# A change to a kernel

A Trainium2 kernel in raw Bass. Each change is traced through the code before it is run; then its result is given, and at the end why.

## The inputs

From the reference program:

~~~python
kernel_name = 'mk_hybrid_d1_jaxref_r8_8713a9'
~~~

The reference program's inputs, by name, type and shape:

~~~text
L0_attn_a_x: float32 [8, 256, 128]
L0_attn_a_Wq: float32 [128, 128]
L0_attn_a_bq: float32 [128]
L0_attn_a_Wk: float32 [128, 128]
L0_attn_a_bk: float32 [128]
L0_attn_a_Wv: float32 [128, 128]
L0_attn_a_bv: float32 [128]
L0_attn_a_Wo: float32 [128, 128]
L0_attn_a_bo: float32 [128]
L0_attn_b_W_K: float32 [16, 64, 128]
L0_attn_b_W_Q: float32 [16, 64, 128]
L0_attn_b_W_V: float32 [16, 64, 128]
L0_attn_b_W_O: float32 [128, 1024]
L0_ffn_centroids: float32 [8, 128]
L0_ffn_ln_g: float32 [8, 128]
L0_ffn_ln_b: float32 [8, 128]
L0_ffn_w1: float32 [8, 512, 128]
L0_ffn_b1: float32 [8, 512]
L0_ffn_w2: float32 [8, 128, 512]
L0_ffn_b2: float32 [8, 128]
~~~

## The kernel

This version passes the check below. Parts that the changes do not touch are left out, as marked.

~~~python
from contextlib import ExitStack
import concourse.bass as bass
from concourse import mybir
F32 = mybir.dt.float32
BF16 = mybir.dt.bfloat16
I32 = mybir.dt.int32
ALU = mybir.AluOpType
ACT = mybir.ActivationFunctionType
AX = mybir.AxisListType
P = 128
NB = 8
L = 256
T = L // P
NT = NB * T
D = 128
EPS = 1e-5
HA = 16
# ... lines 18 to 34 left out
RELOAD = ((0, 1), (1, 4), (4, 6), (6, 8))
RING = 4
BLOCKS = 3
MASKED = -1e30
NE = 8
# ... lines 40 to 50 stand in the diff
XS_AT = WR * WP + XR * ROW + 2 * F
# ... lines 52 to 63 stand in the diff
    r = np.arange(P)
    c[:, C_ID:C_ID + P] = np.eye(P)
    c[:, C_BEFORE:C_BEFORE + P] = r[:, None] < r[None]
    c[:, C_CAUSAL:C_CAUSAL + P] = np.where(r[None] > r[:, None], MASKED, 0.0)
# ... lines 68 to 80 stand in the diff
    r = np.arange(P)
    to = np.zeros((P, 2, 2 * HA), np.float32)
# ... lines 83 to 88 left out
def view(tile, offset, dims, rows=P):
    step = tile[:].ap[0][0]
    return bass.AP(tile, offset, [[step, rows]] + [list(d) for d in dims])
class Own:
    def __init__(self, eng, sem, per):
        self.eng, self.sem, self.per, self.n = eng, sem, per, 0
# ... lines 95 to 97 left out
    def after(self, ins):
        self.n += 1
        assert self.n <= self.per
        ins.then_inc(self.sem, 1)
        self.eng.wait_ge(self.sem, self.base + self.n)
def need(eng, sem, n):
    if not isinstance(n, int) or n > 0:
        eng.wait_ge(sem, n)
def hybrid_layer(nc, x_in, w_a, wo_a, b_a, bo_a, w_b, wo_b, cent, w1, w2, b2, sel_in, const, out):
    ctx = ExitStack()
    with ctx:
        def sb(name, shape, dt=F32):
            return ctx.enter_context(nc.sbuf_tensor(name, shape, dt))
# ... lines 111 to 114 left out
        ps = ctx.enter_context(nc.psum_tensor("ps", [P, 8 * 512], F32))
        wide = ps
        bank = [ps[:, (5 + i) * 512:(6 + i) * 512] for i in range(3)]
        cst = sb("cst", [P, C_COLS])
        ident = cst[:, C_ID:C_ID + P]
# ... lines 120 to 143 left out
        wps = sb("wps", [P, NE * WP])
        wring = [pv[:, i * WP:(i + 1) * WP] for i in range(WR)]
        w2s = sb("w2s", [P, NE * FC * D])
# ... lines 147 to 153 stand in the diff
        rr = sb("rr", [P, 2 * NT])
        rv = sb("rv", [P, NT])
        var2 = sb("var2", [P, NT])
# ... lines 157 to 169 left out
        hsum = sb("hsum", [P, NG * NE], BF16)
        row_f = sb("row_f", [P, NT])
        row = sb("row", [P, NT], I32)
        over = sb("over", [P, NE * JMAX])
        total_s = sb("total_s", [P, NE])
# ... lines 175 to 192 stand in the diff
        ys = [pv[:, XS_AT + (2 + i) * P:XS_AT + (3 + i) * P] for i in range(YR)]
        dest = [sb(f"dest{i}", [P, 1], I32) for i in range(YR)]
        xs_dram = nc.dram_tensor("sorted_in", (NE * NTOK, ROW), F32, kind="Internal").ap()
        x_dram = nc.dram_tensor("after_ffn", (NTOK, D), F32, kind="Internal").ap()
# ... lines 197 to 207 left out
        (a_ve, a_rs, a_xn, a_xT, a_xTs, a_proj, a_qkv, a_p, a_s, a_lm, a_e, a_w, a_ex, a_pv, a_sum, a_y,
         a_x, a_vs, a_df, a_z) = sems("a_", "ve rs xn xT xTs proj qkv p s lm e w ex pv sum y x vs df z")
        in_f, in_b, in_r, filled, in_back = sems("", "in_f in_b in_r filled in_back")
        (n_ve, n_rs) = sems("n_", "ve rs")
        (f_ve, f_rs, f_cf, f_vh, f_res, f_vT, f_vTs, f_aff, f_oh, f_am, f_ea, f_al, f_rank, f_row, f_hs, f_total,
         f_tab, f_sent, f_tx, f_xs, f_h, f_ha, f_hv, f_y, f_ys) = sems(
            "f_", "ve rs cf vh res vT vTs aff oh am ea al rank row hs total tab sent tx xs h ha hv y ys")
        f_ld, f_wl = [sem(f"f_ld{i}") for i in range(XR)], [sem(f"f_wl{i}") for i in range(WR)]
        f_st = [sem(f"f_st{i}") for i in range(YR)]
        (b_w, b_xn, b_xT, b_xTs, b_j, b_qk, b_vp, b_v, b_s, b_mx, b_e, b_r, b_n, b_t, b_pa, b_pd, b_pv,
# ... lines 218 to 241 stand in the diff
            return n[0] * STEPS + n[1]
        def ok(n):
# ... lines 244 to 247 left out
        def group_at(n):
            return divmod(nth(n) - 2 * STEPS - 1, 2 * STEPS)
# ... lines 250 to 272 left out
        def _(sp):
            xv = x_in.rearrange("b (t p) d -> t p b d", p=P)
            xr = xres[:].rearrange("p (n d) -> p n d", d=D)
            def load_x(i):
                sp.dma_start(xr[:, 4 * i:4 * i + 4, :], xv[i // 2][:, i % 2 * 4:i % 2 * 4 + 4, :]).then_inc(in_x[i], 16)
            load_x(0)
            sp.dma_start(cst[:], const).then_inc(in_c, 16)
            load_x(1)
            sp.dma_start(wa[:], w_a).then_inc(in_a, 16)
            sp.dma_start(ba[:], b_a).then_inc(in_a, 16)
            load_x(2)
            load_x(3)
            sp.dma_start(bo_r[:], bo_a).then_inc(in_a, 16)
            sp.dma_start(sel[:], sel_in).then_inc(in_a, 16)
            sp.dma_start(woa[:], wo_a).then_inc(in_a, 16)
            for dst, src in ((cent_s, cent), (wps, w1), (w2s, w2)):
                sp.dma_start(dst[:], src).then_inc(in_f, 16)
            sp.dma_start(b2s[:], bass.AP(b2.tensor, 0, [[0, P], [1, NE * D]])).then_inc(in_f, 16)
            for dst, src in ((wb, w_b), (wob, wo_b)):
                sp.dma_start(dst[:], src).then_inc(in_b, 16)
# ... lines 293 to 328 stand in the diff
            nc.gpsimd.memset(view(kT, 0, [[W_A, NB], [1, P]]), 0.0)
            nc.gpsimd.memset(view(vT, 0, [[W_A, NB], [1, P]]), 0.0)
            nc.gpsimd.memset(zero[:], 0.0)
            nc.gpsimd.memset(ones_bf[:], 1.0).then_inc(zeroed, 1)
# ... lines 333 to 338 left out
            def add_up(r):
# ... lines 340 to 347 left out
                nc.gpsimd.tensor_tensor(view(sum2, r % RP * 4 * P, [[2 * P, 2], [1, 2 * P]]),
                                        view(sum4, 0, [[4 * P, 2], [1, 2 * P]]),
                                        view(sum4, 2 * P, [[4 * P, 2], [1, 2 * P]]), ALU.add).then_inc(a_sum, 1)
# ... lines 351 to 357 left out
            def dispatch(k, g, tiles=range(GT)):
                n = k * NG + g + 1
                pool.wait_ge(f_row, n)
                pool.wait_ge(f_vh, n)
                pool.wait_ge(f_res, n)
                pool.wait_ge(f_al, n)
                for i in tiles:
                    t = g * GT + i
# ... lines 366 to 374 stand in the diff
            pool.wait_ge(filled, 16)
            for g in range(NG):
# ... lines 377 to 384 stand in the diff
                nc.gpsimd.tensor_tensor(view(rstd, lo, [[NB, T], [1, n]]), view(veps, lo, [[NB, T], [1, n]]),
                                        view(mhalf, 0, [[n, T], [1, n]]), ALU.pow).then_inc(n_rs, 1)
# ... lines 387 to 395 left out
            def step(b, j):
# ... lines 397 to 399 left out
                    powers_b(j + 1)
# ... lines 401 to 420 stand in the diff
                act.wait_ge(a_xT, u + 1)
                need(act, a_proj, 3 * (u - 1))
                nc.scalar.copy(xnT[:, u % 2 * UL:(u % 2 + 1) * UL], bank[0]).then_inc(a_xTs, 1)
            def projected(u, i):
# ... lines 425 to 429 left out
                nc.scalar.activation(dst, view(wide, (6, 7, 4)[i] * 512, [[P, 4], [1, P]]), ACT.Identity,
                                     bias=ba[:, i:i + 1]).then_inc(a_qkv, 1)
# ... lines 432 to 437 left out
            def exps_a(t):
                act.wait_ge(a_lm, t + 1)
                e, n = t * SLOTS * P, rest(t) * P
                nc.scalar.activation(ex[:, e + n:e + n + P], smax[:, t * P:(t + 1) * P], ACT.Exp, scale=-ISCALE_A)
# ... lines 442 to 448 stand in the diff
            for u in range(NU):
# ... lines 450 to 457 left out
            def residual(k, g):
                n = k * NG + g + 1
                act.wait_ge(f_cf, n)
                for t in range(g * GT, (g + 1) * GT):
                    x = place_of(k, t) * D
                    last = nc.scalar.activation(pack[:, t * ROW + D:t * ROW + 2 * D], xres[:, x:x + D],
                                                ACT.Identity, bias=shift[:, t:t + 1], scale=plus[:, t:t + 1])
                last.then_inc(f_res, 1)
            def turned_v(k, g):
                n = k * NG + g
                act.wait_ge(f_vT, n + 1)
                need(act, f_aff, n)
                nc.scalar.copy(vTt[:], bank[k][:]).then_inc(f_vTs, 1)
            def exps(k, g):
# ... lines 472 to 504 stand in the diff
                    turned_v(0, g)
                if g > 0:
                    exps(0, g - 1)
            act.wait_ge(in_f, 4 * 16)
            ffn(0)
            def exp_b(n, x):
                act.wait_ge(b_mx, 2 * nth(n) + x + 1)
                for hh in range(2):
                    for t in range(T):
                        o, m = p_at(n, x, hh, t), m_at(n, x) + t * 2 + hh
                        c = (2 * x + hh) * 512 + t * P
                        last = nc.scalar.activation(pb[:, o:o + (t + 1) * P], wide[:, c:c + (t + 1) * P], ACT.Exp,
                                                    bias=nmax[:, m:m + 1], scale=-1.0, accum_out=psum[:, m:m + 1])
                last.then_inc(b_e, 1)
            def copy_p(n, x, hh):
# ... lines 520 to 522 left out
                nc.scalar.copy(pT[:, c:c + BLOCKS * P], bank[hh][:, 0:BLOCKS * P]).then_inc(b_pa, 1)
            def copy_v(n, i):
                act.wait_ge(b_vp, nth(n) + 3)
                c = (i % 2 * HB + i // 2 * 8) * DHB
                nc.scalar.copy(vb[:, c:c + 8 * DHB], bank[2][:]).then_inc(b_v, 1)
# ... lines 528 to 536 stand in the diff
                    copy_p(n, 1, 1)
                if some(bv) and j != 1 or some(b) and j == 1:
# ... lines 539 to 555 stand in the diff
            def turn_xn(u):
# ... lines 557 to 582 left out
            def total(t):
# ... lines 584 to 650 left out
            def turn_v(k, g):
                pe.wait_ge(f_vh, k * NG + g + 1)
                need(pe, f_vTs, k * NG + g)
                for i in range(GT):
                    t = g * GT + i
                    last = nc.tensor.transpose(bank[k][:, i * P:(i + 1) * P], pack[:, t * ROW:t * ROW + D], ident)
                last.then_inc(f_vT, 1)
            def affinity(k, g):
                pe.wait_ge(f_vTs, k * NG + g + 1)
                for i in range(GT):
                    c = aff_at[k][g] + i * NE
                    last = nc.tensor.matmul(wide[:, c:c + NE], vTt[:, i * P:(i + 1) * P], cent_s[:], start=True, stop=True)
                last.then_inc(f_aff, 1)
            def rank(k, g):
# ... lines 665 to 668 left out
                to, at = wide, rank_at[k][g]
                nc.tensor.matmul(to[:, at:at + GT * NE], before[:], onehot[:, c:c + GT * NE], start=True,
                                 stop=False, skip_group_check=True)
                for i in range(GT - 1):
# ... lines 673 to 731 stand in the diff
            for g in range(NG + 1):
# ... lines 733 to 781 left out
            def turn_p(n, x):
                pe.wait_ge(b_n, 2 * nth(n) + x + 1)
                for hh in (1, 0):
# ... lines 785 to 793 left out
                    else:
                        need(pe, b_pd, nth(n))
# ... lines 796 to 802 stand in the diff
                    for c in range(BLOCKS):
# ... lines 804 to 820 left out
            def step(b, j):
# ... lines 822 to 837 left out
                if 0 <= h < NG - 1 and d == 3:
                    pe.wait_ge(b_pa, 3 * nth(n) + 3)
                    turn_v(1, h)
# ... lines 841 to 862 stand in the diff
            def xtile(b, t):
                return xres[:, bass.ds((t * NB + b) * D, D)]
            def statistics(tiles, cols, done):
# ... lines 866 to 872 left out
                nc.vector.tensor_scalar(view(veps, lo, cols), view(mv, 2 * lo + 1, [[2 * d, n] for d, n in cols]), EPS,
                                        None, ALU.add).then_inc(done, 1)
# ... lines 875 to 994 left out
            def spread(g):
                lo = g * GT
                var = view(fmv, 2 * lo + 1, [[2, GT]])
                one, two = vv[:, 2 * lo:2 * lo + GT], vv[:, 2 * lo + GT:2 * lo + 2 * GT]
                fo.after(nc.vector.tensor_scalar(one, var, EPS, None, ALU.add))
                fo.after(nc.vector.reciprocal(rv[:, lo:lo + GT], one))
                fo.after(nc.vector.tensor_tensor(var2[:, lo:lo + GT], var, rv[:, lo:lo + GT], ALU.mult))
                nc.vector.tensor_scalar(two, var2[:, lo:lo + GT], EPS, None, ALU.add).then_inc(f_ve, 1)
# ... lines 1003 to 1018 left out
            def choose(k, g):
# ... lines 1020 to 1031 left out
            def count(k, g):
                lo = g * GT
                own = slice(lo, lo + GT)
                dve.wait_ge(f_oh, k * NG + g + 1)
                with nc.allow_low_precision(reason="counts of at most GT, exact in bfloat16"):
                    nc.vector.tensor_reduce(hsum[:, g * NE:(g + 1) * NE], view(onehot, lo * NE, [[1, NE], [NE, GT]]),
                                            AX.X, ALU.add).then_inc(f_hs, 1)
                fo.after(nc.vector.scalar_tensor_tensor(arg[:, own], amax[:, own], -1.0, root2[:, own],
                                                        ALU.mult, ALU.mult))
                nc.vector.tensor_scalar(arg[:, own], arg[:, own], 80.0, None, ALU.min).then_inc(f_am, 1)
            def place(k, g):
                lo = g * GT
                own = slice(lo, lo + GT)
                dve.wait_ge(f_rank, k * NG + g + 1)
                fo.after(nc.vector.tensor_tensor(experts_of(pick, lo, GT), view(wide, rank_at[k][g], [[NE, GT], [1, NE]]),
                                                 experts_of(onehot, lo, GT), ALU.mult))
                fo.after(nc.vector.tensor_reduce(row_f[:, own], experts_of(pick, lo, GT), AX.X, ALU.add))
                nc.vector.tensor_copy(row[:, own], row_f[:, own]).then_inc(f_row, 1)
# ... lines 1050 to 1126 stand in the diff
                means(0, g)
                spread(g)
            for g in range(NG + 2):
# ... lines 1130 to 1134 left out
                if 0 <= g - 1 < NG:
                    choose(0, g - 1)
# ... lines 1137 to 1142 stand in the diff
            nc.vector.tensor_scalar(wb[:, 0:HB * DHB], wb[:, 0:HB * DHB], float(DHB) ** -0.5, None,
                                    ALU.mult).then_inc(b_w, 1)
            def statistics_b(q):
                lo, hi = RELOAD[q]
# ... lines 1147 to 1188 left out
            def step(b, j):
# ... lines 1190 to 1223 left out
                if 0 <= h < NG - 1:
# ... lines 1225 to 1227 left out
                    if d == 1:
                        spread(h)
                    if d == 2:
# ... lines 1231 to 1239 stand in the diff
            dve.wait_ge(f_sent, NT * 16)
            nc.vector.tensor_copy(view(pack, 2 * D + 1, [[GT * ROW, NG], [2 * ROW, T], [ROW, 2]]),
                                  view(cst, C_TOKEN, [[2, NG], [NB, T], [1, 2]]))
# ... lines 1243 to 1254 stand in the diff
    import concourse.bacc as bacc
    from concourse.bass_utils import run_bass_kernel_spmd as run
# ... lines 1257 to 1282 left out
~~~

## The check

Each version is built for the chip and then run in the instruction-level simulator with its race detector on. The run must end, and the outputs must be finite and agree with the reference within bounds. A version can fail by a data race, a semaphore race, a deadlock, NaN or inf, wrong values, a read of memory that it has not written, or a refusal by the build. The simulator fills memory that was never written with NaN and refuses most reads of bytes that still belong to an earlier tile.

## Change 1, to the kernel above

~~~diff
--- before.py
+++ after.py
@@ -40,11 +40,18 @@
 F = 512
 FC = F // P
 NTOK = NB * L
-NSLOT = (NTOK + NE * (P - 1)) // P
-NDYN = NSLOT - NE
-JMAX = NTOK // P - 1
 GT = 4
 NG = NT // GT
+PASS = ((0, 1, 2, 3), (0, 1, 2), (3,))
+PTOK = tuple(len(g) * GT * P for g in PASS)
+NSLOT = tuple((n + NE * (P - 1)) // P for n in PTOK)
+NDYN = tuple(n - NE for n in NSLOT)
+S0 = (0, NSLOT[0], NSLOT[0] + NSLOT[1], sum(NSLOT))
+D0 = (0, NDYN[0], NDYN[0] + NDYN[1])
+START = (0, 0, PTOK[1])
+RUN = ((S0[0], S0[1]), (S0[1], S0[3]))
+NDMAX = max(NDYN)
+JMAX = NTOK // P - 1
 ROW = 2 * D + 2
 WP = F + FC + 2
 XR, WR, YR = 8, 4, 4
@@ -52,12 +59,12 @@
 SKIP = 4096.0
 C_ID, C_BEFORE, C_OPEN, C_CAUSAL, C_FIRST, C_UPTO = 0, 128, 256, 384, 512, 520
 C_SLOT = C_UPTO + NE * NE
-C_NEXT = C_SLOT + NDYN
-C_FULL = C_NEXT + NDYN
+C_NEXT = C_SLOT + NDMAX
+C_FULL = C_NEXT + NDMAX
 C_TOKEN = C_FULL + JMAX
 C_PART = C_TOKEN + NT
 C_REGION = C_PART + 1
-C_COLS = C_REGION + GT * NE
+C_COLS = C_REGION + 2 * GT * NE
 def constants():
     import numpy as np
     c = np.zeros((P, C_COLS), np.float32)
@@ -68,13 +75,14 @@
     c[:, C_FIRST:C_FIRST + NE] = NE - np.arange(NE)
     e = np.arange(NE)
     c[:, C_UPTO:C_UPTO + NE * NE] = (e[None] <= e[:, None]).astype(np.float32).reshape(-1)
-    c[:, C_SLOT:C_SLOT + NDYN] = np.arange(NDYN)
-    c[:, C_NEXT:C_NEXT + NDYN] = P * (1 + np.arange(NDYN))
+    c[:, C_SLOT:C_SLOT + NDMAX] = np.arange(NDMAX)
+    c[:, C_NEXT:C_NEXT + NDMAX] = P * (1 + np.arange(NDMAX))
     c[:, C_FULL:C_FULL + JMAX] = P * (1 + np.arange(JMAX))
     n = np.arange(NT)
     c[:, C_TOKEN:C_TOKEN + NT] = r[:, None] + P * (n // NB) + L * (n % NB)
     c[:, C_PART] = r
     c[:, C_REGION:C_REGION + GT * NE] = np.tile(NTOK * e, GT)
+    c[:, C_REGION + GT * NE:C_COLS] = np.tile(NTOK * e + START[2], GT)
     return c
 def selections():
     import numpy as np
@@ -147,7 +155,7 @@
         b2s = sb("b2s", [P, NE * D])
         before = sb("before", [P, P], BF16)
         ones_bf = sb("ones_bf", [P, P], BF16)
-        region = sb("region", [1, GT * NE], BF16)
+        region = sb("region", [1, 2 * GT * NE], BF16)
         zero = sb("zero", [P, 8 * ROW])
         fmv = sb("fmv", [P, NT * 2])
         vv = sb("vv", [P, 2 * NT])
@@ -175,18 +183,18 @@
         extra = sb("extra", [P, NE])
         upto = sb("upto", [P, NE * NE])
         end = sb("end", [P, NE])
-        past = sb("past", [P, NDYN * NE])
-        owner_f = sb("owner_f", [P, NDYN])
-        own_w2 = sb("own_w2", [P, NDYN], I32)
-        own_wp = sb("own_wp", [P, NDYN], I32)
+        past = sb("past", [P, NDMAX * NE])
+        owner_f = sb("owner_f", [P, NDMAX])
+        own_w2 = sb("own_w2", [P, NDMAX], I32)
+        own_wp = sb("own_wp", [P, NDMAX], I32)
         step_r = sb("step_r", [P, NE])
         step_v = sb("step_v", [P, NE])
-        past2 = sb("past2", [P, NDYN * NE])
-        first_f = sb("first_f", [P, NDYN])
-        first_r = sb("first_r", [P, NDYN], I32)
-        past3 = sb("past3", [P, NDYN * NE])
-        valid = sb("valid", [P, NDYN])
-        skip = sb("skip", [P, NSLOT])
+        past2 = sb("past2", [P, NDMAX * NE])
+        first_f = sb("first_f", [P, NDMAX])
+        first_r = sb("first_r", [P, NDMAX], I32)
+        past3 = sb("past3", [P, NDMAX * NE])
+        valid = sb("valid", [P, NDMAX])
+        skip = sb("skip", [P, S0[3]])
         xs = [pv[:, WR * WP + i * ROW:WR * WP + (i + 1) * ROW] for i in range(XR)]
         xsT = [pv[:, XS_AT + i * P:XS_AT + (i + 1) * P] for i in range(2)]
         hT = [pv[:, WR * WP + XR * ROW + i * F:WR * WP + XR * ROW + (i + 1) * F] for i in range(2)]
@@ -218,24 +226,40 @@
          b_z, b_o, b_x) = sems("b_", "w xn xT xTs j qk vp v s mx e r n t pa pd pv z o x")
         own_ln, own_sm, own_sum, own_f = sems("own_", "ln sm sum f")
         block = ctx.enter_context(nc.Block())
-        def loaded(tile, engine, limit):
+        def loaded(tile, n, engine, limit):
             return nc.values_load_multi_w_load_instructions(
-                tile[0:1, :], engines=[engine], min_val=0, max_val=limit,
+                tile[0:1, 0:n], engines=[engine], min_val=0, max_val=limit,
                 skip_runtime_bounds_check_because="clamped on the chip to this range")[1]
-        def landed(k, s, ring, total=NSLOT):
-            return 16 * (k * ((total - 1 - s % ring) // ring + 1) + s // ring)
-        def wait_all(eng, sem_list, k, total):
+        def slot(m):
+            q = sum(m >= S0[i] for i in (1, 2))
+            return q, m - S0[q]
+        def dyn(m):
+            q, s = slot(m)
+            return D0[q] + s - NE
+        def landed(i, ring):
+            return 16 * (i // ring)
+        def wait_all(eng, sem_list, total):
+            n = len(sem_list)
             for i, sm in enumerate(sem_list):
-                eng.wait_ge(sm, landed(k + 1, i, len(sem_list), total))
-        def w1_of(s):
-            return (wps, s * WP) if s < NE else (wring[(s - NE) % WR], 0)
+                eng.wait_ge(sm, 16 * ((total - 1 - i) // n + 1))
+        def w1_of(m):
+            s = slot(m)[1]
+            return (wps, s * WP) if s < NE else (wring[dyn(m) % WR], 0)
+        def depth(m):
+            return 2 if slot(m)[0] == 0 else 1
         jb = wide[:, 4 * 512:5 * 512]
         wb_ = [wide[:, i * 512:(i + 1) * 512] for i in range(5)]
-        aff_at = ((2 * 512, 6 * 512, 2 * 512, 6 * 512), (5 * 512, 5 * 512, 5 * 512, 2 * 512))
-        rank_at = ((7 * 512, 3 * 512, 7 * 512, 3 * 512), (5 * 512, 5 * 512, 5 * 512, 3 * 512))
-        total_at = 0
-        turned_ps = (bank[0], wb_[2])
-        hid_act, hid_dve = (bank[1], wb_[3]), (bank[2], wb_[4])
+        aff_at = ((2 * 512, 6 * 512, 2 * 512, 6 * 512), 4 * (5 * 512,))
+        rank_at = ((7 * 512, 3 * 512, 7 * 512, 3 * 512), 4 * (5 * 512,))
+        total_at = (0, 5 * 512 + 64, 5 * 512 + 64)
+        def turned_ps(m):
+            return (bank[0], wb_[2])[m % 2] if m < S0[1] else wb_[1]
+        def hid_act(m):
+            return ((bank[1], wb_[3]) if m < S0[1] else (wb_[2], wb_[3]))[m % 2]
+        def hid_dve(m):
+            return ((bank[2], wb_[4]) if m < S0[1] else (wb_[4], bank[2]))[m % 2]
+        def y_ps(m):
+            return wb_[m % 2 if m < S0[1] else 0][:, 0:D]
         def at(b, j):
             return (b + j // STEPS, j % STEPS)
         def nth(n):
@@ -293,36 +317,41 @@
             sp.wait_ge(zeroed, 1)
             sp.dma_start(xs_dram.rearrange("(p n r) d -> p n (r d)", p=P, r=8),
                          view(zero, 0, [[0, NE * NTOK // P // 8], [1, 8 * ROW]])).then_inc(filled, 16)
-            def slots(k):
-                def load(s):
-                    need(sp, f_ys, k * NSLOT + max(s - XR + 1, 0))
-                    src = xs_dram[s * NTOK:s * NTOK + P, :] if s < NE else xs_dram[bass.ds(at_r[s - NE], P), :]
-                    sp.dma_start(xs[s % XR][:], src).then_inc(f_ld[s % XR], 16)
+            def slots(q):
+                def load(m):
+                    s = m - S0[q]
+                    need(sp, f_ys, max(m - XR + 1, 0))
+                    src = xs_dram[s * NTOK + START[q]:s * NTOK + START[q] + P, :] if s < NE else \
+                        xs_dram[bass.ds(at_r[s - NE], P), :]
+                    sp.dma_start(xs[m % XR][:], src).then_inc(f_ld[m % XR], 16)
                 def load_w(d):
-                    need(sp, f_y, k * NSLOT + (NE + d - WR + 1 if d >= WR else 0))
-                    sp.dma_start(wring[d % WR][:], w1[:, bass.ds(at_w[d], WP)]).then_inc(f_wl[d % WR], 16)
-                sp.wait_ge(f_sent, (k + 1) * NT * 16)
-                for s in range(NE):
-                    load(s)
-                sp.wait_ge(f_tab, k + 1)
-                at_r = loaded(first_r, mybir.EngineType.SP, NE * NTOK - P)
-                at_w = loaded(own_wp, mybir.EngineType.SP, (NE - 1) * WP)
-                for d in range(WR):
+                    before = [m for m in range(S0[3]) if slot(m)[1] >= NE and dyn(m) == D0[q] + d - WR]
+                    need(sp, f_y, before[0] + 1 if before else 0)
+                    place = (D0[q] + d) % WR
+                    sp.dma_start(wring[place][:], w1[:, bass.ds(at_w[d], WP)]).then_inc(f_wl[place], 16)
+                sp.wait_ge(f_sent, (NT if q == 0 else 2 * NT - GT if q == 1 else 2 * NT) * 16)
+                for m in range(S0[q], S0[q] + NE):
+                    load(m)
+                sp.wait_ge(f_tab, q + 1)
+                at_r = loaded(first_r, NDYN[q], mybir.EngineType.SP, NE * NTOK - P)
+                at_w = loaded(own_wp, NDYN[q], mybir.EngineType.SP, (NE - 1) * WP)
+                for d in range(min(WR, NDYN[q])):
                     load_w(d)
-                for s in range(NE, NSLOT):
-                    load(s)
+                for s in range(NE, NSLOT[q]):
+                    load(S0[q] + s)
                     if s - NE >= WR + 3:
                         load_w(s - NE - 3)
-                for d in range(NDYN - 3, NDYN):
+                for d in range(max(NDYN[q] - 3, WR), NDYN[q]):
                     load_w(d)
             slots(0)
-            wait_all(sp, f_st, 0, NSLOT)
+            wait_all(sp, f_st, S0[1])
             bv = x_dram.rearrange("(b t p) d -> t p b d", p=P, t=T)
             for i, (lo, hi) in enumerate(RELOAD):
                 for t in range(T):
                     sp.dma_start(xr[:, t * NB + lo:t * NB + hi, :], bv[t][:, lo:hi, :]).then_inc(in_x[i], 16)
             slots(1)
-            wait_all(sp, f_st, 1, NSLOT)
+            slots(2)
+            wait_all(sp, f_st, S0[3])
         @block.gpsimd
         def _(pool):
             nc.gpsimd.memset(mhalf[:], -0.5)
@@ -366,9 +395,9 @@
                     nc.gpsimd.indirect_dma_start(
                         out=xs_dram, out_offset=bass.IndirectOffsetOnAxis(ap=row[:, t:t + 1], axis=0),
                         in_=pack[:, t * ROW:(t + 1) * ROW], in_offset=None).then_inc(f_sent, 16)
-            def give_back(k, s, place):
-                q = s % YR
-                pool.wait_ge(f_ys, k * NSLOT + s + 1)
+            def give_back(m, place):
+                q = m % YR
+                pool.wait_ge(f_ys, m + 1)
                 nc.gpsimd.indirect_dma_start(
                     out=place, out_offset=bass.IndirectOffsetOnAxis(ap=dest[q][:, 0:1], axis=0),
                     in_=ys[q][:], in_offset=None, bounds_check=NTOK - 1, oob_is_err=False).then_inc(f_st[q], 16)
@@ -377,8 +406,8 @@
                 powers(0, g)
             for g in range(NG):
                 dispatch(0, g)
-            for s in range(NSLOT):
-                give_back(0, s, x_dram)
+            for m in range(*RUN[0]):
+                give_back(m, x_dram)
             def powers_b(q):
                 lo, n = RELOAD[q][0], RELOAD[q][1] - RELOAD[q][0]
                 pool.wait_ge(n_ve, q + 1)
@@ -401,20 +430,23 @@
                 h, d = group_at(n)
                 if 0 <= h < NG - 1 and d == 2:
                     powers(1, h)
-                if 0 <= h < NG - 1 and d == 7:
-                    dispatch(1, h, [0])
-                if 1 <= h and d < GT - 1:
-                    dispatch(1, h - 1, [d + 1])
-            for i in range(XR):
-                pool.wait_ge(f_ld[i], landed(1, i, XR))
+                if 0 <= h < NG - 1 and d >= 6:
+                    dispatch(1, h, [d - 6])
+                if 1 <= h and d < GT - 2:
+                    dispatch(1, h - 1, [d + 2])
+            wait_all(pool, f_ld, S0[1])
             powers_b(0)
             powers_b(1)
             all_steps(step, 0, 0)
-            dispatch(1, NG - 2)
+            dispatch(1, NG - 2, range(1, GT))
             powers(1, NG - 1)
-            dispatch(1, NG - 1)
-            for s in range(NSLOT):
-                give_back(1, s, out.rearrange("b l d -> (b l) d"))
+            for m in range(*RUN[1]):
+                give_back(m, out.rearrange("b l d -> (b l) d"))
+                i = m - S0[1] - 9
+                if 0 <= i < GT:
+                    if i == 0:
+                        pool.wait_ge(f_sent, (2 * NT - GT) * 16)
+                    dispatch(1, NG - 1, [i])
         @block.scalar
         def _(act):
             def turned(u):
@@ -442,7 +474,7 @@
                 nc.scalar.activation(ex[:, e:e + n], ex[:, e:e + n], ACT.Exp, scale=ISCALE_A).then_inc(a_e, 1)
             act.wait_ge(in_c, 16)
             nc.scalar.copy(before[:], cst[:, C_BEFORE:C_BEFORE + P])
-            nc.scalar.copy(region[:], cst[0:1, C_REGION:C_REGION + GT * NE]).then_inc(in_r, 1)
+            nc.scalar.copy(region[:], cst[0:1, C_REGION:C_COLS]).then_inc(in_r, 1)
             turned(0)
             act.wait_ge(in_a, 5 * 16)
             act.wait_ge(zeroed, 1)
@@ -472,33 +504,37 @@
                 act.wait_ge(f_am, k * NG + g + 1)
                 nc.scalar.activation(ea[:, g * GT:(g + 1) * GT], arg[:, g * GT:(g + 1) * GT],
                                      ACT.Exp).then_inc(f_ea, 1)
+            def normed(m):
+                tile, c = w1_of(m)
+                act.wait_ge(f_tx, m + 1)
+                need(act, f_h, m - 1)
+                if slot(m)[1] >= NE:
+                    act.wait_ge(f_wl[dyn(m) % WR], landed(dyn(m), WR) + 16)
+                nc.scalar.activation(xsT[m % 2][:], turned_ps(m)[:, 0:P], ACT.Identity,
+                                     bias=tile[:, c + F + FC + 1:c + F + FC + 2],
+                                     scale=tile[:, c + F + FC:c + F + FC + 1]).then_inc(f_xs, 1)
+            def hidden(m):
+                tile, b = w1_of(m)
+                act.wait_ge(f_h, m + 1)
+                need(act, f_y, m - 1)
+                for c in (0, 1):
+                    last = nc.scalar.activation(hT[m % 2][:, c * P:(c + 1) * P], hid_act(m)[:, c * P:(c + 1) * P],
+                                                ACT.Relu, bias=tile[:, b + F + c:b + F + c + 1])
+                last.then_inc(f_ha, 1)
             def ffn(k):
-                def normed(s):
-                    m = k * NSLOT + s
-                    tile, c = w1_of(s)
-                    act.wait_ge(f_tx, m + 1)
-                    need(act, f_h, m - 1)
-                    if s >= NE:
-                        act.wait_ge(f_wl[(s - NE) % WR], landed(k, s - NE, WR, NDYN) + 16)
-                    nc.scalar.activation(xsT[s % 2][:], turned_ps[s % 2][:, 0:P], ACT.Identity,
-                                         bias=tile[:, c + F + FC + 1:c + F + FC + 2],
-                                         scale=tile[:, c + F + FC:c + F + FC + 1]).then_inc(f_xs, 1)
-                def hidden(s):
-                    m = k * NSLOT + s
-                    tile, b = w1_of(s)
-                    act.wait_ge(f_h, m + 1)
-                    need(act, f_y, m - 1)
-                    for c in (0, 1):
-                        last = nc.scalar.activation(hT[s % 2][:, c * P:(c + 1) * P],
-                                                    hid_act[s % 2][:, c * P:(c + 1) * P], ACT.Relu,
-                                                    bias=tile[:, b + F + c:b + F + c + 1])
-                    last.then_inc(f_ha, 1)
-                normed(0)
-                normed(1)
-                for s in range(NSLOT):
-                    hidden(s)
-                    if s + 2 < NSLOT:
-                        normed(s + 2)
+                lo, hi = RUN[k]
+                normed(lo)
+                normed(lo + 1)
+                for m in range(lo, hi):
+                    hidden(m)
+                    if m + 2 < hi:
+                        normed(m + 2)
+                    if k == 1 and m - lo == 4:
+                        turned_v(1, NG - 1)
+                    if k == 1 and m - lo == 6:
+                        residual(1, NG - 1)
+                    if k == 1 and m - lo == 8:
+                        exps(1, NG - 1)
             for g in range(NG + 1):
                 if g < NG:
                     residual(0, g)
@@ -528,9 +564,12 @@
             def step(b, j):
                 n, n1 = (b, j), at(b, j + 1)
                 bv = b + j // 2
+                h, d = group_at(n)
                 if ok(n):
                     copy_p(n, 0, 1)
                     copy_p(n, 0, 0)
+                if 0 <= h < NG - 1 and d == 5:
+                    exps(1, h)
                 if ok(n1):
                     exp_b(n1, 0)
                 if ok(n):
@@ -539,17 +578,11 @@
                     copy_v(n, (j + 2) % STEPS)
                 if ok(n1):
                     exp_b(n1, 1)
-                h, d = group_at(n)
                 if 0 <= h < NG - 1 and d == 3:
                     turned_v(1, h)
                     residual(1, h)
-                if 0 <= h < NG - 1 and d == 5:
-                    exps(1, h)
             act.wait_ge(f_sent, NT * 16)
             all_steps(step, 3, 0)
-            residual(1, NG - 1)
-            turned_v(1, NG - 1)
-            exps(1, NG - 1)
             ffn(1)
         @block.tensor
         def _(pe):
@@ -673,59 +706,66 @@
                     nc.tensor.matmul(view(to, at + (i + 1) * NE, [[NE, GT - 1 - i], [1, NE]]), ones_bf[:],
                                      view(onehot, c + i * NE, [[0, GT - 1 - i], [1, NE]]), start=False, stop=False,
                                      skip_group_check=True)
-                for h in range(g):
+                for h in range(0 if (k, g) != (1, NG - 1) else g, g):
                     nc.tensor.matmul(view(to, at, [[NE, GT], [1, NE]]), ones_bf[:],
                                      view(hsum, h * NE, [[0, GT], [1, NE]]), start=False, stop=False,
                                      skip_group_check=True)
-                nc.tensor.matmul(to[:, at:at + GT * NE], ones_bf[0:1, :], region[:], start=False, stop=True,
-                                 skip_group_check=True).then_inc(f_rank, 1)
-            def totals(k):
-                pe.wait_ge(f_hs, (k + 1) * NG)
-                for h in range(NG):
-                    last = nc.tensor.matmul(wide[:, total_at:total_at + NE], ones_bf[:],
-                                            hsum[:, h * NE:(h + 1) * NE], start=h == 0, stop=h == NG - 1)
+                r = GT * NE if (k, g) == (1, NG - 1) else 0
+                nc.tensor.matmul(to[:, at:at + GT * NE], ones_bf[0:1, :], region[:, r:r + GT * NE], start=False,
+                                 stop=True, skip_group_check=True).then_inc(f_rank, 1)
+            def totals(q):
+                pe.wait_ge(f_hs, (NG, 2 * NG - 1, 2 * NG)[q])
+                for h in PASS[q]:
+                    last = nc.tensor.matmul(wide[:, total_at[q]:total_at[q] + NE], ones_bf[:],
+                                            hsum[:, h * NE:(h + 1) * NE], start=h == PASS[q][0],
+                                            stop=h == PASS[q][-1])
                 last.then_inc(f_total, 1)
+            def turn_x(m):
+                pe.wait_ge(f_ld[m % XR], landed(m, XR) + 16)
+                need(pe, f_xs, m + 1 - depth(m))
+                nc.tensor.transpose(turned_ps(m)[:, 0:P], xs[m % XR][:, 0:D], ident).then_inc(f_tx, 1)
+            def hidden(m):
+                tile, b = w1_of(m)
+                pe.wait_ge(f_xs, m + 1)
+                need(pe, f_ha, m - 1)
+                need(pe, f_hv, m - 1)
+                for c in range(FC):
+                    last = nc.tensor.matmul((hid_act, hid_dve)[c // 2](m)[:, c % 2 * P:(c % 2 + 1) * P],
+                                            tile[:, b + c * P:b + (c + 1) * P], xsT[m % 2][:], start=True, stop=True)
+                last.then_inc(f_h, 1)
+            def output(m, at_e):
+                s = slot(m)[1]
+                pe.wait_ge(f_ha, m + 1)
+                pe.wait_ge(f_hv, m + 1)
+                need(pe, f_ys, m + 1 - depth(m))
+                for c in range(FC):
+                    w = w2s[:, s * F + c * D:s * F + (c + 1) * D] if s < NE else \
+                        w2s[:, bass.ds(at_e[s - NE] + c * D, D)]
+                    last = nc.tensor.matmul(y_ps(m), hT[m % 2][:, c * P:(c + 1) * P], w, start=c == 0, stop=c == FC - 1)
+                last.then_inc(f_y, 1)
             def ffn(k):
-                def turn_x(s):
-                    m = k * NSLOT + s
-                    pe.wait_ge(f_ld[s % XR], landed(k, s, XR) + 16)
-                    need(pe, f_xs, m - 1)
-                    nc.tensor.transpose(turned_ps[s % 2][:, 0:P], xs[s % XR][:, 0:D],
-                                        ident).then_inc(f_tx, 1)
-                def hidden(s):
-                    m = k * NSLOT + s
-                    tile, b = w1_of(s)
-                    pe.wait_ge(f_xs, m + 1)
-                    need(pe, f_ha, m - 1)
-                    need(pe, f_hv, m - 1)
-                    for c in range(FC):
-                        last = nc.tensor.matmul((hid_act, hid_dve)[c // 2][s % 2][:, c % 2 * P:(c % 2 + 1) * P],
-                                                tile[:, b + c * P:b + (c + 1) * P], xsT[s % 2][:], start=True,
-                                                stop=True)
-                    last.then_inc(f_h, 1)
-                def output(s):
-                    m = k * NSLOT + s
-                    pe.wait_ge(f_ha, m + 1)
-                    pe.wait_ge(f_hv, m + 1)
-                    need(pe, f_ys, m - 1)
-                    for c in range(FC):
-                        w = w2s[:, s * F + c * D:s * F + (c + 1) * D] if s < NE else \
-                            w2s[:, bass.ds(at_e[s - NE] + c * D, D)]
-                        last = nc.tensor.matmul(wide[:, s % 2 * 512:s % 2 * 512 + D], hT[s % 2][:, c * P:(c + 1) * P], w,
-                                                start=c == 0, stop=c == FC - 1)
-                    last.then_inc(f_y, 1)
-                turn_x(0)
-                turn_x(1)
-                for s in range(NSLOT):
-                    hidden(s)
-                    if s + 2 < NSLOT:
-                        turn_x(s + 2)
-                    if s > 0:
-                        if s - 1 == NE - 2:
-                            pe.wait_ge(f_tab, k + 1)
-                            at_e = loaded(own_w2, mybir.EngineType.PE, (NE - 1) * F)
-                        output(s - 1)
-                output(NSLOT - 1)
+                lo, hi = RUN[k]
+                at_e = []
+                turn_x(lo)
+                turn_x(lo + 1)
+                for m in range(lo, hi):
+                    if k == 1 and m - lo == 5:
+                        turn_v(1, NG - 1)
+                    if k == 1 and m - lo == 7:
+                        affinity(1, NG - 1)
+                    if k == 1 and m - lo == 10:
+                        rank(1, NG - 1)
+                        totals(2)
+                    hidden(m)
+                    if m + 2 < hi:
+                        turn_x(m + 2)
+                    if m > lo:
+                        q, s = slot(m - 1)
+                        if s == NE - 2:
+                            pe.wait_ge(f_tab, q + 1)
+                            at_e = loaded(own_w2, NDYN[q], mybir.EngineType.PE, (NE - 1) * F)
+                        output(m - 1, at_e)
+                output(hi - 1, at_e)
             pe.wait_ge(a_x, NU)
             pe.wait_ge(in_r, 1)
             pe.wait_ge(in_f, 4 * 16)
@@ -796,7 +836,7 @@
                         h, d = group_at(n)
                         if 0 <= h < NG - 1 and d == 5:
                             pe.wait_ge(f_oh, NG + h + 1)
-                        if 0 <= h < NG - 1 and d == 7:
+                        if 0 <= h < NG - 1 and d == 6:
                             pe.wait_ge(f_row, NG + h + 1)
                         if n[1] == 1:
                             need(pe, b_x, n[0])
@@ -841,22 +881,20 @@
                 if 0 <= h < NG - 1 and d == 4:
                     pe.wait_ge(b_pd, nth(n) + 1)
                     affinity(1, h)
-                if 0 <= h < NG - 1 and d == 6:
+                if 0 <= h < NG - 1 and d == 5:
                     pe.wait_ge(b_pd, nth(n) + 1)
                     rank(1, h)
+                    if h == NG - 2:
+                        totals(1)
                 if j == 1 and some(b + 1):
                     turn_xb(b + 1)
                 if j == 0 and some(b - 1):
                     out_proj_b(n)
                 if ok(n):
                     values_b(n)
-            pe.wait_ge(f_ys, NSLOT)
+            pe.wait_ge(f_ys, S0[1])
             pe.wait_ge(b_w, 1)
             all_steps(step, 3, 1)
-            turn_v(1, NG - 1)
-            affinity(1, NG - 1)
-            rank(1, NG - 1)
-            totals(1)
             ffn(1)
         @block.vector
         def _(dve):
@@ -1050,77 +1088,94 @@
                 dve.wait_ge(f_ea, k * NG + g + 1)
                 fo.after(nc.vector.tensor_scalar(pmax[:, own], ea[:, own], 1.0, None, ALU.add))
                 nc.vector.reciprocal(view(pack, lo * ROW + 2 * D, [[ROW, GT]]), pmax[:, own]).then_inc(f_al, 1)
-            def tables(k):
-                dve.wait_ge(f_total, k + 1)
-                total = wide[:, total_at:total_at + NE]
-                ov = over[:].rearrange("p (e j) -> p e j", j=JMAX)
-                nc.vector.tensor_copy(total_s[:], total)
-                fo.after(nc.vector.tensor_tensor(ov, view(wide, total_at, [[1, NE], [0, JMAX]]),
-                                                 view(cst, C_FULL, [[0, NE], [1, JMAX]]), ALU.is_gt))
+            def take_totals(q):
+                dve.wait_ge(f_total, q + 1)
+                fo.after(nc.vector.tensor_copy(total_s[:], wide[:, total_at[q]:total_at[q] + NE]))
+            def tables(q):
+                nd, jm = NDYN[q], PTOK[q] // P - 1
+                ov = over[:, 0:NE * jm].rearrange("p (e j) -> p e j", j=jm)
+                fo.after(nc.vector.tensor_tensor(ov, view(total_s, 0, [[1, NE], [0, jm]]),
+                                                 view(cst, C_FULL, [[0, NE], [1, jm]]), ALU.is_gt))
                 fo.after(nc.vector.tensor_reduce(extra[:], ov, AX.X, ALU.add))
                 up = upto[:].rearrange("p (a b) -> p a b", b=NE)
                 fo.after(nc.vector.tensor_tensor(up, view(cst, C_UPTO, [[NE, NE], [1, NE]]),
                                                  view(extra, 0, [[0, NE], [1, NE]]), ALU.mult))
                 nc.vector.tensor_scalar(step_r[:], extra[:], -float(P), float(NTOK), ALU.mult, ALU.add)
                 fo.after(nc.vector.tensor_reduce(end[:], up, AX.X, ALU.add))
-                pa = past[:].rearrange("p (s e) -> p s e", e=NE)
-                fo.after(nc.vector.tensor_tensor(pa, view(end, 0, [[0, NDYN], [1, NE]]),
-                                                 view(cst, C_SLOT, [[1, NDYN], [0, NE]]), ALU.is_le))
-                fo.after(nc.vector.tensor_reduce(owner_f[:], pa, AX.X, ALU.add))
-                nc.vector.tensor_scalar(own_wp[:], owner_f[:], float(NE - 1), float(WP), ALU.min, ALU.mult)
-                fo.after(nc.vector.tensor_scalar(own_w2[:], owner_f[:], float(NE - 1), float(F), ALU.min, ALU.mult))
-                pa2 = past2[:].rearrange("p (s e) -> p s e", e=NE)
-                fo.after(nc.vector.tensor_tensor(pa2, pa, view(step_r, 0, [[0, NDYN], [1, NE]]), ALU.mult))
-                fo.after(nc.vector.tensor_reduce(first_f[:], pa2, AX.X, ALU.add))
-                fo.after(nc.vector.tensor_tensor(first_f[:], first_f[:], cst[:, C_NEXT:C_NEXT + NDYN], ALU.add))
-                nc.vector.tensor_scalar(first_r[:], first_f[:], float(NE * NTOK - P), None,
-                                        ALU.min).then_inc(f_tab, 1)
-                nc.vector.tensor_scalar(skip[:, 0:NE], total_s[:], cst[:, C_PART:C_PART + 1], SKIP, ALU.is_le,
+                pa = past[:, 0:nd * NE].rearrange("p (s e) -> p s e", e=NE)
+                fo.after(nc.vector.tensor_tensor(pa, view(end, 0, [[0, nd], [1, NE]]),
+                                                 view(cst, C_SLOT, [[1, nd], [0, NE]]), ALU.is_le))
+                fo.after(nc.vector.tensor_reduce(owner_f[:, 0:nd], pa, AX.X, ALU.add))
+                nc.vector.tensor_scalar(own_wp[:, 0:nd], owner_f[:, 0:nd], float(NE - 1), float(WP), ALU.min, ALU.mult)
+                fo.after(nc.vector.tensor_scalar(own_w2[:, 0:nd], owner_f[:, 0:nd], float(NE - 1), float(F), ALU.min, ALU.mult))
+                pa2 = past2[:, 0:nd * NE].rearrange("p (s e) -> p s e", e=NE)
+                fo.after(nc.vector.tensor_tensor(pa2, pa, view(step_r, 0, [[0, nd], [1, NE]]), ALU.mult))
+                fo.after(nc.vector.tensor_reduce(first_f[:, 0:nd], pa2, AX.X, ALU.add))
+                fo.after(nc.vector.tensor_tensor(first_f[:, 0:nd], first_f[:, 0:nd], cst[:, C_NEXT:C_NEXT + nd], ALU.add))
+                nc.vector.tensor_scalar(first_r[:, 0:nd], first_f[:, 0:nd], float((NE - 1) * NTOK + PTOK[q] - P),
+                                        float(START[q]), ALU.min, ALU.add).then_inc(f_tab, 1)
+                nc.vector.tensor_scalar(skip[:, S0[q]:S0[q] + NE], total_s[:], cst[:, C_PART:C_PART + 1], SKIP, ALU.is_le,
                                         ALU.mult)
                 nc.vector.tensor_tensor(step_v[:, 0:NE - 1], total_s[:, 1:NE], total_s[:, 0:NE - 1], ALU.subtract)
                 fo.after(nc.vector.memset(step_v[:, NE - 1:NE], -4.0 * NTOK))
                 fo.after(nc.vector.scalar_tensor_tensor(step_v[:], extra[:], float(P), step_v[:], ALU.mult, ALU.add))
-                pa3 = past3[:].rearrange("p (s e) -> p s e", e=NE)
-                fo.after(nc.vector.tensor_tensor(pa3, pa, view(step_v, 0, [[0, NDYN], [1, NE]]), ALU.mult))
-                fo.after(nc.vector.tensor_reduce(valid[:], pa3, AX.X, ALU.add))
-                fo.after(nc.vector.scalar_tensor_tensor(valid[:], valid[:], total_s[:, 0:1],
-                                                        cst[:, C_NEXT:C_NEXT + NDYN], ALU.add, ALU.subtract))
-                fo.after(nc.vector.tensor_scalar(skip[:, NE:], valid[:], cst[:, C_PART:C_PART + 1], SKIP, ALU.is_le,
+                pa3 = past3[:, 0:nd * NE].rearrange("p (s e) -> p s e", e=NE)
+                fo.after(nc.vector.tensor_tensor(pa3, pa, view(step_v, 0, [[0, nd], [1, NE]]), ALU.mult))
+                fo.after(nc.vector.tensor_reduce(valid[:, 0:nd], pa3, AX.X, ALU.add))
+                fo.after(nc.vector.scalar_tensor_tensor(valid[:, 0:nd], valid[:, 0:nd], total_s[:, 0:1],
+                                                        cst[:, C_NEXT:C_NEXT + nd], ALU.add, ALU.subtract))
+                fo.after(nc.vector.tensor_scalar(skip[:, S0[q] + NE:S0[q + 1]], valid[:, 0:nd], cst[:, C_PART:C_PART + 1], SKIP, ALU.is_le,
                                                  ALU.mult))
+            def before_y(m, at_e):
+                q, s = m % YR, slot(m)[1]
+                dve.wait_ge(f_ld[m % XR], landed(m, XR) + 16)
+                need(dve, f_st[q], landed(m, YR))
+                t = xs[m % XR]
+                b2e = b2s[:, s * D:(s + 1) * D] if s < NE else b2s[:, bass.ds(at_e[s - NE] // FC, D)]
+                nc.vector.tensor_tensor(dest[q][:], t[:, 2 * D + 1:ROW], skip[:, m:m + 1], ALU.max)
+                fo.after(nc.vector.scalar_tensor_tensor(t[:, D:2 * D], b2e, t[:, 2 * D:2 * D + 1], t[:, D:2 * D],
+                                                        ALU.mult, ALU.add))
+            def hidden(m):
+                tile, b = w1_of(m)
+                dve.wait_ge(f_h, m + 1)
+                need(dve, f_y, m - 1)
+                for c in (2, 3):
+                    last = nc.vector.tensor_scalar(hT[m % 2][:, c * P:(c + 1) * P],
+                                                   hid_dve(m)[:, (c - 2) * P:(c - 1) * P],
+                                                   tile[:, b + F + c:b + F + c + 1], 0.0, ALU.add, ALU.max)
+                last.then_inc(f_hv, 1)
+            def finish(m):
+                dve.wait_ge(f_y, m + 1)
+                t = xs[m % XR]
+                nc.vector.scalar_tensor_tensor(ys[m % YR][:], y_ps(m), t[:, 2 * D:2 * D + 1], t[:, D:2 * D], ALU.mult,
+                                               ALU.add).then_inc(f_ys, 1)
             def ffn(k):
-                def before_y(s):
-                    q = s % YR
-                    dve.wait_ge(f_ld[s % XR], landed(k, s, XR) + 16)
-                    need(dve, f_st[q], landed(k, s, YR))
-                    t = xs[s % XR]
-                    b2e = b2s[:, s * D:(s + 1) * D] if s < NE else b2s[:, bass.ds(at_e[s - NE] // FC, D)]
-                    nc.vector.tensor_tensor(dest[q][:], t[:, 2 * D + 1:ROW], skip[:, s:s + 1], ALU.max)
-                    fo.after(nc.vector.scalar_tensor_tensor(t[:, D:2 * D], b2e, t[:, 2 * D:2 * D + 1], t[:, D:2 * D],
-                                                            ALU.mult, ALU.add))
-                def hidden(s):
-                    m = k * NSLOT + s
-                    tile, b = w1_of(s)
-                    dve.wait_ge(f_h, m + 1)
-                    need(dve, f_y, m - 1)
-                    for c in (2, 3):
-                        last = nc.vector.tensor_scalar(hT[s % 2][:, c * P:(c + 1) * P],
-                                                       hid_dve[s % 2][:, (c - 2) * P:(c - 1) * P],
-                                                       tile[:, b + F + c:b + F + c + 1], 0.0, ALU.add, ALU.max)
-                    last.then_inc(f_hv, 1)
-                def finish(s):
-                    dve.wait_ge(f_y, k * NSLOT + s + 1)
-                    t = xs[s % XR]
-                    nc.vector.scalar_tensor_tensor(ys[s % YR][:], wide[:, s % 2 * 512:s % 2 * 512 + D],
-                                                   t[:, 2 * D:2 * D + 1], t[:, D:2 * D], ALU.mult,
-                                                   ALU.add).then_inc(f_ys, 1)
-                for s in range(NSLOT):
+                lo, hi = RUN[k]
+                at_e = []
+                for m in range(lo, hi):
+                    q, s = slot(m)
                     if s == NE:
-                        at_e = loaded(own_w2, mybir.EngineType.DVE, (NE - 1) * F)
-                    before_y(s)
-                    hidden(s)
-                    if s > 0:
-                        finish(s - 1)
-                finish(NSLOT - 1)
+                        at_e = loaded(own_w2, NDYN[q], mybir.EngineType.DVE, (NE - 1) * F)
+                    before_y(m, at_e)
+                    hidden(m)
+                    if m > lo:
+                        finish(m - 1)
+                    if k == 1 and m - lo == 0:
+                        spread(NG - 1)
+                    if k == 1 and m - lo == 1:
+                        tables(1)
+                    if k == 1 and m - lo == 2:
+                        norm(1, NG - 1)
+                    if k == 1 and m - lo == 7:
+                        choose(1, NG - 1)
+                    if k == 1 and m - lo == 8:
+                        count(1, NG - 1)
+                    if k == 1 and m - lo == 10:
+                        place(1, NG - 1)
+                        take_totals(2)
+                    if k == 1 and m - lo == 13:
+                        tables(2)
+                finish(hi - 1)
             dve.wait_ge(a_x, NU)
             nc.vector.tensor_copy(view(pack, 2 * D + 1, [[ROW, NT]]), cst[:, C_TOKEN:C_TOKEN + NT])
             for g in range(2):
@@ -1137,6 +1192,7 @@
                     count(0, g - 1)
                 if 0 <= g - 2:
                     place(0, g - 2)
+            take_totals(0)
             tables(0)
             ffn(0)
             dve.wait_ge(in_b, 2 * 16)
@@ -1231,9 +1287,10 @@
                         norm(1, h)
                     if d == 4:
                         choose(1, h)
+                        count(1, h)
                     if d == 5:
-                        count(1, h)
-                    if d == 6:
+                        if h == NG - 2:
+                            take_totals(1)
                         place(1, h)
             statistics_b(0)
             norm_b(0)
@@ -1243,12 +1300,6 @@
             all_steps(step, 3, 1)
             dve.wait_ge(b_x, NB)
             means(1, NG - 1)
-            spread(NG - 1)
-            norm(1, NG - 1)
-            choose(1, NG - 1)
-            count(1, NG - 1)
-            place(1, NG - 1)
-            tables(1)
             ffn(1)
 def kernel(**inputs):
     import numpy as np
~~~

### Trace

1. The diff, hunk by hunk.
 - Constants: `PASS`, `PTOK`, per-pass `NSLOT`, `NDYN`, `S0`, `D0`, `START`, `RUN`.
 - `cst`: a second region block. `region`: 64 columns.
 - Table tiles are sized by `NDMAX`, and `skip` has `S0[3]` columns.
 - Helpers: `slot`, `dyn`, `landed`, `wait_all`, `depth`, and new PSUM maps `turned_ps`, `hid_act`, `hid_dve`, `y_ps`, `aff_at`, `rank_at`, `total_at`.
 - SP: `slots(q)` for three passes, using `f_ld`, `f_wl`, `f_sent`, `f_tab`.
 - Pool: `give_back(m)`, earlier dispatches, and group 3 dispatched inside the second run.
 - ACT: global `normed` and `hidden`; group 3 routing inside `ffn(1)`; `exps` moved.
 - PE: `totals(q)`, `turn_x`, `hidden`, `output`; group 3 routing inside `ffn(1)`; rank at d 5.
 - DVE: `take_totals`, `tables(q)`, `before_y`, `finish`; group 3 routing and `tables(1)`, `tables(2)` inside `ffn(1)`; count at d 4, place at d 5.

2. Numbers. PTOK = (2048, 1536, 512). NSLOT = (3064//128, 2552//128, 1528//128) = (23, 19, 11). NDYN = (15, 11, 3), S0 = (0, 23, 42, 53), D0 = (0, 15, 26), RUN = ((0,23),(23,53)). Old NSLOT was 23, so pass 0 is unchanged. SBUF growth is about 312 bytes per partition (cst 128, region 64, skip 120), which is small.

3. Is `region` exact in BF16? The second block holds 2048e + 1536 = 512(4e+3), with 4e+3 at most 31. It is exact.

4. Do the loads keep their counts? Load m increments `f_ld[m % 8]`, and the readers wait `16*(m//8)+16`. For m = 23 that is slot 7, value 48, the third load there. For m = 52 it is slot 4, value 112, the seventh. Reuse waits `f_ys` at m-7, which is `finish(m-8)`. `wait_all(pool, f_ld, 23)` gives 48 for i = 0..6 and 32 for i = 7, which matches. This closes.

5. Are weight loads ordered? For q=1, `range(4)` gives d 0..3, s = 15..18 gives 4..7, and the tail `range(8, 11)` gives 8..10. For q=2, d 0..2 come from the first loop and both others are empty. `load_w(0)` of q=1 looks for dyn 11, m=19, so `f_y` 20, after the last use of ring place 3, which is 15 % 4. Closed.

6. Do group 3 scatters meet pass-1 loads in DRAM? Pass-1 dynamic rows are at most e*2048 + 11*128 for a real owner, and unused slots clamp to 7*2048+1536-128. Each 128-row load ends by offset 1536, where group 3 starts. Pass 2 reaches at most 7*2048+1920 = NE*NTOK-P, the declared limit. `pool.wait_ge(f_sent, (2 * NT - GT) * 16)` stands before the first group 3 scatter, so SP's wait for 448 cannot be met by later scatters. Closed.

7. Can the second run deadlock on the single transpose bank? `turn_x(24)` waits `f_xs` 24, set by `normed(23)`, which needs `f_tx` 24 from `turn_x(23)`. At trip m, `turn_x(m+2)` waits `normed(m+1)`, which ACT issues before its `hidden(m)`. `output(m)` waits `f_ys` m, and DVE's `finish(m-1)` does not wait for anything later. Pass 2 loads need 512 on `f_sent`, from dispatches at give_back m = 32..35, which wait on place at DVE trip 33, well before m = 42. There is no cycle.

8. Are the banks of the second run disjoint? Turned uses bank 1, hid_act 2 and 3, hid_dve 4 and 7, y 0. Group 3 uses bank 6 for `turn_v`, and bank 5 for affinity, rank and totals. These are disjoint apart from bank 5's own sharing.

9. Bank 5 at d 5, h=2: PE issues rank and then totals(1). DVE runs `take_totals(1)` before `place(1, h)`, so totals has finished before place reads. At trip m-lo==10, PE issues `rank(1, NG - 1)` then `totals(2)`, whose wait `f_hs` 8 was met by `count` at trip 8. DVE here runs `place(1, NG - 1)` first, waiting on `f_rank`, then `take_totals(2)`. So place reads bank 5 columns 0..31 while totals(2) may write columns 64..71 of the same bank. The Trainium skill's page "PSUM — Partial Sum Buffer" says that access by two engines to one bank and quadrant collides even on disjoint columns. Nothing printed orders the two. This is a possible bank conflict at m = 33.

10. Who writes `skip` before its reads? `before_y` reads `skip[:, m:m + 1]`. `tables(0)` writes columns `S0[0]`..`S0[1]`, that is 0..22. Columns 23..30 are written only by `tables(1)`, through `skip[:, S0[q]:S0[q] + NE]`, and 31..41 by the end of the same call. The old code called `tables(1)` before `ffn(1)`; that call is removed, and only `take_totals(1)` remains before the run, at d 5. The sole new call is `if k == 1 and m - lo == 1: tables(1)`.

11. First trips on DVE with k=1. Trip m=23: `before_y(23)` waits `f_ld[7]` at 48, then takes the max of the token column and `skip[:, 23:24]`. It then runs `hidden(23)` and `spread(3)`. Trip m=24: `before_y(24)` reads `skip[:, 24:25]`, `hidden(24)`, `finish(23)`, and only then `tables(1)`. Trip m=25 reads column 25, now written.

12. Could columns 23 and 24 have been written elsewhere? `skip` is its own `sb` tile, enlarged by this diff from 23 to 53 columns. The left-out lines are unchanged, and the old tile had no column 23. The printed writers are the two in `tables`. DVE is in order, so no schedule brings `tables(1)` ahead of these reads. Pass 2 does not share the fault: `tables(2)` at m = 36 precedes m = 42.

13. Do the shared tables survive? `tables(2)` rewrites `own_w2` and `first_r` at m = 36; PE loaded its values at trip 30, DVE at 31, and SP before load 31. The waits on `f_y` and `f_ld` order these. Closed.

14. Weighing. The read of `skip` columns 23 and 24 is certain on every schedule, and is met at the first slot of the second run. The contents are unwritten bytes, NaN in the simulator, and feed `dest`, which addresses the output scatter. The bank 5 overlap comes ten slots later and is only possible in time, though a detector that orders by bank may report it. The forecast is a failure by reading never-written memory, with NaN as the form it may take and the bank conflict as the second candidate.

Verdict before the run: it reads memory that it has not written, or goes out of bounds (chance of passing: 4 in 100).

### Result

The version read memory that it had not written, or went out of bounds.

~~~text
RuntimeError: Attempt to read data for sbuf tensor skip (id: 75) accessed memory that's uninitialized
~~~

## Trying a fix

Steps 10 to 12 found this: tensor `skip` is read at columns 23 and 24 by `before_y` before `tables(1)`. Their eight-column write needs only `total_s`, so it belongs in `take_totals`. Step 9's bank 5 order is mended too.

~~~diff
--- before.py
+++ after.py
@@ -1092,4 +1092,6 @@
                 dve.wait_ge(f_total, q + 1)
                 fo.after(nc.vector.tensor_copy(total_s[:], wide[:, total_at[q]:total_at[q] + NE]))
+                nc.vector.tensor_scalar(skip[:, S0[q]:S0[q] + NE], total_s[:], cst[:, C_PART:C_PART + 1], SKIP, ALU.is_le,
+                                        ALU.mult)
             def tables(q):
                 nd, jm = NDYN[q], PTOK[q] // P - 1
@@ -1115,6 +1117,4 @@
                 nc.vector.tensor_scalar(first_r[:, 0:nd], first_f[:, 0:nd], float((NE - 1) * NTOK + PTOK[q] - P),
                                         float(START[q]), ALU.min, ALU.add).then_inc(f_tab, 1)
-                nc.vector.tensor_scalar(skip[:, S0[q]:S0[q] + NE], total_s[:], cst[:, C_PART:C_PART + 1], SKIP, ALU.is_le,
-                                        ALU.mult)
                 nc.vector.tensor_tensor(step_v[:, 0:NE - 1], total_s[:, 1:NE], total_s[:, 0:NE - 1], ALU.subtract)
                 fo.after(nc.vector.memset(step_v[:, NE - 1:NE], -4.0 * NTOK))
@@ -1172,6 +1172,6 @@
                         count(1, NG - 1)
                     if k == 1 and m - lo == 10:
+                        take_totals(2)
                         place(1, NG - 1)
-                        take_totals(2)
                     if k == 1 and m - lo == 13:
                         tables(2)
~~~

Columns 23 to 30 are now written at d 5 of group 2, and columns 31 to 41 still at trip 24, before slot 31. The moved write adds no `fo.after`; a later one in `tables(0)` or `place` orders it before its readers. `take_totals(2)` waits only for PE work that `count` already released. The remaining risk is a second fault at the start of the second run, where left-out lines fix which PSUM banks are still being read. Chance of passing: 70 in 100.

The patched version passed the check.

The pass confirms the cure of the `skip` read. "needs only `total_s`" is false: the moved write also reads `cst[:, C_PART:C_PART + 1]`, loaded earlier. "waits only for PE work that `count` already released" partly guesses at `rank`'s left-out lines, but that wait is met before it is reached: the vector engine's `hidden(33)` has waited for `f_h` 34, which PE raises only after `rank(1, NG - 1)` and `totals(2)` of the same trip. So "Step 9's bank 5 order is mended too" is false: `place(1, NG - 1)` already came after `totals(2)`, and the swap mends nothing. The patched version was not run on a chip.

## Why change 1 failed

The rule comes from the check: no read of bytes never written. Before the change, `tables(1)` stood ahead of `ffn(1)`, so the vector engine's in-order queue, with the waits of `fo.after`, put every write of `skip` for the second run before its first read.

A chip could be harmed, though this was not run: `skip` decides which rows past an expert's count are sent out of bounds. With other bytes there, `dest` can let such rows overwrite real tokens or drop real ones.

The trace in hindsight. The forecast before the run was right. Step 10 decided it by asking which call writes columns 23 to 30, and step 11 by running trips 23 and 24 in order. Step 12 relied partly on left-out lines being unchanged; the pass of the patched version, which for the second run adds no earlier write than that of columns 23 to 30, agrees with it. Step 9 is false where it says that nothing printed orders the two accesses to bank 5, and step 14 repeats the error as an overlap that is possible in time. At trip 33 PE issues `totals(2)` before `hidden(33)`, and the Trainium skill's page "TensorE: Matmul & The Clock Gate" says that matmuls complete in program order. The vector engine's own `hidden(33)` waits for `f_h` 34 and stands before `place(1, NG - 1)`, so the bank is no longer being written when `place` reads it.

To carry over. When a table builder is moved into the loop that consumes it, list each column range it writes and the first trip that reads it; each range must be written, with the write ordered, before that read. Here the read stands at the head of the first trip, so its column must be written before the loop.
